# Stack of gated cross-attention, windowed attention, expert and Fourier filter layers

A Trainium2 kernel in raw Bass, and a series of changes to it. Each change is traced through the code, then its result is given.

The kernel keeps the activations of 16 sequences in the SBUF tensor `X` and runs a chain of layers over them, each in one or more `Phase` blocks, each of which owns its buffers and semaphores and ends with `sem_clear` and an all-engine barrier. Within a phase each engine in use runs its own instruction stream, mostly over the sequences through `run_pipeline` or `each_round`, with stages offset against each other and many buffers indexed by the sequence parity `s.p`. In `window_attention` the Tensor engine forms queries, keys, values, scores and outputs in PSUM, Scalar does copies, squares and exponentials, Vector does norms, rotations and reductions, and GpSimd does the roots and half of the rotation. A producing instruction, or the last of a group, increments a semaphore, and its consumer waits for a count that is mostly computed from the sequence number `s.n`. The helper `after` guards buffer reuse by waiting for the earlier sequence's reader, and it skips the first sequences, which have no such reader.

## The inputs

The reference program's inputs, by name, type and shape:

~~~text
x: float32 [16, 128, 256]
ctx_1024: float32 [16, 128, 256]
mask_Bx1xSxS2_ik1: int32 [16, 1, 128, 128]
g_xattn: float32 [4]
g_ffn: float32 [4]
L0_xattn_W_q: float32 [256, 256]
L0_xattn_b_q: float32 [256]
L0_xattn_W_k: float32 [256, 256]
L0_xattn_b_k: float32 [256]
L0_xattn_W_v: float32 [256, 256]
L0_xattn_b_v: float32 [256]
L0_xattn_W_o: float32 [256, 256]
L0_xattn_b_o: float32 [256]
L0_ffn_gate_w: float32 [16, 256]
L0_ffn_w1: float32 [16, 256, 128]
L0_ffn_w3: float32 [16, 256, 128]
L0_ffn_w2: float32 [16, 128, 256]
L1_xattn_W1: float32 [256, 256]
L1_xattn_b1: float32 [256]
L1_xattn_W2: float32 [256, 256]
L1_xattn_b2: float32 [256]
L1_xattn_gamma: float32 [256]
L1_xattn_beta: float32 [256]
L1_ffn_wqkv: float32 [2, 256, 1536]
L1_ffn_q_scale: float32 [2, 64]
L1_ffn_k_scale: float32 [2, 64]
L1_ffn_wo: float32 [2, 512, 256]
L1_ffn_ln_g: float32 [2, 256]
L1_ffn_ln_b: float32 [2, 256]
L1_ffn_w1: float32 [2, 256, 1364]
L1_ffn_b1: float32 [2, 1364]
L1_ffn_w2: float32 [2, 682, 256]
L1_ffn_b2: float32 [2, 256]
L2_xattn_W_kv: float32 [256, 512]
L2_xattn_W_q: float32 [256, 256]
L2_xattn_W_proj: float32 [256, 256]
L2_xattn_b_proj: float32 [256]
L2_ffn_gate_w: float32 [16, 256]
L2_ffn_w1: float32 [16, 256, 256]
L2_ffn_w2: float32 [16, 256, 256]
L2_ffn_shared_gu: float32 [512, 256]
L2_ffn_shared_down: float32 [256, 256]
L3_xattn_Wq: float32 [256, 256]
L3_xattn_bq: float32 [256]
L3_xattn_Wk: float32 [256, 256]
L3_xattn_bk: float32 [256]
L3_xattn_Wv: float32 [256, 256]
L3_xattn_bv: float32 [256]
L3_xattn_Wo: float32 [256, 256]
L3_xattn_bo: float32 [256]
L3_xattn_phase: float32 [16, 1, 1]
L3_ffn_w_freq_real: float32 [256, 256]
L3_ffn_w_freq_imag: float32 [256, 256]
L3_ffn_bias: float32 [256]
~~~

## The kernel

This version passes the check below. Parts that the changes do not touch are left out, as marked.

~~~python
from contextlib import ExitStack
import numpy as np
import concourse.bass as bass
from concourse import mybir
P = 128
NB, S, D = 16, 128, 256
KC = D // P
E, TOPK = 16, 4
GT = 512
NG = NB * S // GT
TPG = GT // P
H16, DH = 16, 16
LH, LD = 8, 64
INNER = LH * LD
HID = int(D * 4 * 2 / 3)
F32 = mybir.dt.float32
BF16 = mybir.dt.bfloat16
I32 = mybir.dt.int32
ALU = mybir.AluOpType
ACT = mybir.ActivationFunctionType
AXX = mybir.AxisListType.X
UNIT_GLU, UNIT_ONE = 3 * D, 2 * D
# ... lines 23 to 28 left out
ARENA = 2 * L1F + MLP1
MLP1_AT = 2 * L1F
assert L2F <= ARENA and L0F <= MLP1_AT
HEADS_W = 4 * KC * D
SLOT = HEADS_W + 6 + D
C_IDENT, C_PARITY, C_SHIFT, C_CAUSAL, C_ROPE = 0, P, 3 * P, 4 * P, 5 * P
CONSTS = C_ROPE + 4 * LD
COLS1X, ROWS1X = 3 * KC, 3 * D
COLS1F, ROWS1F = 2 * KC + 2 * UNITS1, D + 2 * LD
class Step:
    def __init__(self, n, parity, half):
        self.n, self.p, self.h = n, parity, half
def run_pipeline(eng, pieces, count=NB):
    low, high = min(off for _, off in pieces), max(off for _, off in pieces)
# ... lines 43 to 62 left out
def at(fn, g):
    return lambda s: fn(s, g)
def after(eng, sem, value, s=None, first=0):
    if s is not None and isinstance(s.n, int) and s.n < first:
        return
    if isinstance(value, int) and value <= 0:
        return
    eng.wait_ge(sem, value)
def last(s):
    return isinstance(s.n, int) and s.n == NB - 1
def seq(t, s):
    if isinstance(s.n, int):
        return t[:, s.n, :]
    return t[:, bass.ds(s.n, 1), :].rearrange("p a d -> p (a d)")
class Phase:
# ... lines 78 to 80 left out
    def __enter__(self):
        return self
    def sb(self, name, shape, dt=F32):
        return self.ctx.enter_context(self.nc.sbuf_tensor(f"{self.name}_{name}", shape, dt))
    def ps(self, name, shape, dt=F32):
        return self.ctx.enter_context(self.nc.psum_tensor(f"{self.name}_{name}", shape, dt))
    def sem(self, name):
        s = self.ctx.enter_context(self.nc.semaphore(f"{self.name}_{name}"))
# ... lines 89 to 94 left out
    def __exit__(self, kind, *rest):
        if kind is None:
            self.work.close()
            for s in self.sems:
                self.nc.gpsimd.sem_clear(s)
            self.nc.all_engine_barrier()
            self.ctx.close()
class Core:
    def __init__(self, nc, ctx, dram):
        self.nc, self.dram = nc, dram
        def sb(name, shape, dt=F32):
            return ctx.enter_context(nc.sbuf_tensor(name, shape, dt))
# ... lines 107 to 124 left out
        self.loaded = {n: ctx.enter_context(nc.semaphore(f"loaded_{n}")) for n in names}
        self.s_gate = ctx.enter_context(nc.semaphore("gates_ready"))
# ... lines 127 to 135 left out
            for a in range(0, n, n // 4):
                self.dma(eng, name, self.arena[:, a:a + n // 4], d[f"w_{name}"][:, a:a + n // 4])
        elif name == "L1x":
            self.dma(eng, name, self.arena[:, MLP1_AT:MLP1_AT + MLP1], d["w_L1x"])
            self.dma(eng, name, self.vec1x[:, 0:COLS1X], d["col_L1x"])
            self.dma(eng, name, self.vec1x[:, COLS1X:], d["row_L1x"].partition_broadcast(P))
        elif name == "ctx":
            for b in range(0, NB, NB // 4):
                some = slice(b, b + NB // 4)
                self.dma(eng, name, self.ctxT[:, some], d["ctxT"][some].rearrange("b p k t -> p b k t"))
                self.dma(eng, name, self.ctx[:, some], d["ctx"][some].rearrange("b t d -> t b d"))
        elif name == "L3f":
            self.dma(eng, name, self.arena[:, 0:3 * KC * D], d["dft"])
            self.dma(eng, name, self.arena[:, 3 * KC * D:5 * KC * D], d["w_L3f"])
            self.dma(eng, name, self.arena[:, 5 * KC * D:5 * KC * D + D], d["row_L3f"].partition_broadcast(P))
        else:
            i = int(name[-1])
            self.dma(eng, name, self.arena[:, i * L1F:(i + 1) * L1F], d[f"w_{name}"])
            self.dma(eng, name, self.vec1f[:, i, 0:COLS1F], d[f"col_{name}"])
            self.dma(eng, name, self.vec1f[:, i, COLS1F:], d[f"row_{name}"].partition_broadcast(P))
    def wait(self, eng, name):
        n = {"L0x": 2, "L2x": 2, "L3x": 2, "L0f": 4, "L2f": 4, "const": 4, "ctx": 8}.get(name, 3)
        eng.wait_ge(self.loaded[name], 16 * n)
class Chain:
    def __init__(self, eng, sem, base=0):
        self.eng, self.sem, self.base, self.n = eng, sem, base, 0
    def __call__(self, ins, wait=True):
        ins.then_inc(self.sem, 1)
        self.n += 1
        if wait:
            self.eng.wait_ge(self.sem, self.base + self.n)
MAGIC = float(0x5F3759DF)
def guess_rsqrt(vec, y, v):
    return vec.tensor_scalar(y.bitcast(I32), v.bitcast(I32), -0.5, MAGIC, ALU.mult, ALU.add)
def rsqrt(vec, link, y, v, t):
    link(guess_rsqrt(vec, y, v))
    for _ in range(3):
        link(vec.tensor_tensor(t, y, y, ALU.mult))
        link(vec.tensor_tensor(t, t, v, ALU.mult))
        link(vec.tensor_scalar(t, t, -0.5, 1.5, ALU.mult, ALU.add))
        link(vec.tensor_tensor(y, y, t, ALU.mult))
def finish_stats(nc, link, c, groups, eps):
    v = nc.vector
    parts = c.stats[:, :, 0:3 * groups].rearrange("p b (g s) -> p b g s", s=3)
    means, m2 = parts[:, :, :, 1], parts[:, :, :, 2]
    dev, var, t = c.dev[:, :, 0:groups], c.var[:, :], c.tmp[:, :]
    link(v.tensor_reduce(c.mean[:, :], means, AXX, ALU.add))
    link(v.tensor_scalar(c.mean[:, :], c.mean[:, :], 1.0 / groups, None, ALU.mult))
    link(v.tensor_tensor(dev, means, c.mean[:, :].unsqueeze(2).broadcast_to([P, NB, groups]), ALU.subtract))
    link(v.tensor_tensor(dev, dev, dev, ALU.mult))
    link(v.tensor_reduce(t, dev, AXX, ALU.add))
    link(v.tensor_reduce(var, m2, AXX, ALU.add))
    link(v.tensor_scalar(var, var, 1.0 / D, eps, ALU.mult, ALU.add))
    link(v.scalar_tensor_tensor(var, t, 1.0 / groups, var, ALU.mult, ALU.add))
    rsqrt(v, link, c.rstd[:, :], var, t)
def normalize(nc, c, dst, src, s):
    return nc.vector.tensor_scalar(dst, src, per_seq(c.mean, s), per_seq(c.rstd, s), ALU.subtract, ALU.mult)
def dram_seq(t, s, form):
    return t[s.n] if isinstance(s.n, int) else t[bass.ds(s.n, 1)].rearrange(form)
def per_seq(t, s):
    return t[:, s.n:s.n + 1] if isinstance(s.n, int) else t[:, bass.ds(s.n, 1)]
def each_round(pieces, first=-2, final=NB + 2):
    for t in range(first, final):
        for fn, off in pieces:
            if 0 <= t + off < NB:
                fn(Step(t + off, (t + off) % 2, (t + off) // 2))
def heads_attention(nc, c, name, gate, mask=None, loads=()):
    with Phase(nc, name) as ph:
        W = c.slot[:, 0:HEADS_W].rearrange("p (m k n) -> p m k n", m=4, k=KC)
        wq, wk, wv, wo = W[:, 0], W[:, 1], W[:, 2], W[:, 3]
        cols = c.slot[:, HEADS_W:HEADS_W + 6]
        bq, bk, bv, bo = cols[:, 0:2], cols[:, 2:4], cols[:, 4:6], c.slot[:, HEADS_W + 6:SLOT]
        hn = ph.sb("hn", [P, 2, D])
        hT, cT, qT, kc = (ph.sb(n, [P, 2, KC, P]) for n in ("hT", "cT", "qT", "kc"))
        kEO = ph.sb("kEO", [P, 2, KC, 2, P])
        vx = ph.sb("vx", [P, 2, H16, 32])
        pr = ph.sb("pr", [P, 2, 4, 512])
        nmx = ph.sb("nmx", [P, 2, H16])
        pT = ph.sb("pT", [P, 4, 512])
        oS = ph.sb("oS", [P, 4, P])
        rs = ph.sb("rs", [P, H16])
        on, oT = ph.sb("on", [P, D]), ph.sb("oT", [P, KC, P])
        bvb = ph.sb("bvb", [P, KC, P])
# ... lines 219 to 233 left out
        def _(sp):
            if mask is not None:
                sp.dma_start(mi[:, :, :], mask.rearrange("b q k -> q b k")).then_inc(s_mi, 16)
            for load in loads:
                load(sp)
            def context_in(s):
                after(sp, s_V, s.n - 1)
                sp.dma_start(cT[:, s.p], c.dram["ctxT"][s.n]).then_inc(s_ctx[s.p], 16)
            each_round([(context_in, 1)])
        @block.gpsimd
        def _(pool):
            nc.gpsimd.memset(vx[:, :, :, :], 0.0).then_inc(s_zero, 1)
            pool.wait_ge(s_zero, 1)
            nc.gpsimd.memset(vx[:, :, :, DH:DH + 1], 1.0).then_inc(s_zero, 1)
            pool.wait_ge(c.s_gate, 1)
            pool.wait_ge(s_b, 4)
            nc.gpsimd.tensor_scalar(gbo[:, :], gbo[:, :], c.gates[:, gate:gate + 1], None, ALU.mult).then_inc(s_bias, 1)
            pool.wait_ge(s_bias, 1)
            def keys(s):
                pool.wait_ge(s_kc, s.n + 1)
                for eo in range(2):
                    ins = nc.gpsimd.tensor_tensor(kEO[:, s.p, :, eo], kc[:, s.p],
                                                  c.parity[:, eo, :].unsqueeze(1).broadcast_to([P, KC, P]), ALU.mult)
                ins.then_inc(s_k, 1)
            def output_bias(s):
                pool.wait_ge(s_ln, s.n + 1)
                nc.gpsimd.tensor_tensor(seq(c.X, s), seq(c.X, s), gbo[:, :], ALU.add).then_inc(s_xb, 1)
            each_round([(output_bias, 0), (keys, 1)])
        @block.tensor
# ... lines 263 to 309 left out
            def values_in(s):
                after(pe, s_pT0, 2 * s.n - 2)
                for k in range(KC):
                    mm = nc.tensor.matmul(psP[:, 0, 0:D], cT[:, s.p, k], wv[:, k], start=(k == 0), stop=(k == KC - 1))
                mm.then_inc(s_V, 1)
# ... lines 315 to 381 left out
        def _(dve):
# ... lines 383 to 387 left out
            ins.then_inc(s_b, 1)
            finish_stats(nc, Chain(dve, s_fin), c, 2, 1e-5)
            if mask is not None:
                dve.wait_ge(s_mi, 16)
# ... lines 392 to 396 left out
            def rows(s):
                after(dve, s_T, s.n - 1)
                normalize(nc, c, hn[:, s.p], seq(c.X, s), s).then_inc(s_ln, 1)
# ... lines 400 to 410 left out
            def values_in(s):
                dve.wait_ge(s_V, s.n + 1)
                after(dve, s_pv, s.n * 4 - 4)
                nc.vector.tensor_copy(vx[:, s.p, :, 0:DH], psP[:, 0, 0:D].rearrange("p (h d) -> p h d", h=H16)).then_inc(s_vx, 1)
# ... lines 415 to 444 left out
def tokens_in(nc, c, name, xT, src, affine=None, gate_w=None, scores_dram=None, shift=False, loads=()):
    with Phase(nc, name) as ph:
# ... lines 447 to 461 left out
        def _(sp):
            for load in loads:
                load(sp)
            if routed:
                sp.wait_ge(s_wo, 4)
                sp.dma_start(scores_dram, wT[:, :, :].rearrange("e b t -> e (b t)")).then_inc(s_sc, 16)
                sp.wait_ge(s_sc, 16)
# ... lines 469 to 529 left out
        def _(dve):
            c.wait(dve, "const")
            if shift:
                dve.wait_ge(s_lg, 1)
                nc.vector.tensor_copy(c.stats[:, :, 6:12], psL[:, 0, 0:NB * 6].rearrange("p (b s) -> p b s", b=NB)).then_inc(s_sh, 1)
                dve.wait_ge(s_sh, 1)
            finish_stats(nc, Chain(dve, s_fin), c, 4 if shift else 2, 1e-5)
            def rows(s):
                after(dve, s_T, s.n - 1, s, 2)
                if not shift:
                    normalize(nc, c, hn[:, s.p], seq(src, s), s).then_inc(s_ln, 1)
                    return
                normalize(nc, c, hn[:, s.p, 0:P], seq(src, s)[:, 0:P], s).then_inc(s_ln, 1)
                dve.wait_ge(s_lg, s.n + 2)
                normalize(nc, c, hn[:, s.p, P:D], psL[:, s.p, 0:P], s).then_inc(s_ln, 1)
# ... lines 545 to 548 left out
            if routed:
                dve.wait_ge(s_lgo, NB)
                routing(nc, dve, Chain(dve, s_r), s_e, lg, sel, eq, run, run2, top, red)
def routing(nc, dve, link, s_e, lg, sel, eq, run, run2, top, red):
    v = nc.vector
# ... lines 554 to 581 left out
ROUTING_STEPS = 5 + NB + 3 + 8 + 8
def units(nc, c, name, weights, xT, plan, func, gate, scores_dram=None, bias=None, row=None, state=None,
          into_x=True, loads=()):
    U = len(plan)
    assert U % 2 == 0
    scored = [u for u, (_, _, e) in enumerate(plan) if e is not None]
    last_use = {plan[u][2]: u for u in scored}
    with Phase(nc, name) as ph:
        RING = 4
# ... lines 591 to 612 left out
        def _(sp):
            for load in loads:
                load(sp)
            if not scored:
                return
            def scores_in(n):
                for e in range(E):
                    if e >= RING:
                        ready(sp, s_act, n, last_use[e - RING], 0)
                    else:
                        ready(sp, s_act, n, last_use[e - RING + E] - U, 0)
                    sp.dma_start(sc[:, e % RING], wide(scores_dram[e:e + 1], n).rearrange("a t -> (a t)").partition_broadcast(P)) \
                      .then_inc(s_sc[e % RING], 16)
            groups(sp, scores_in)
# ... lines 627 to 651 left out
        def _(act):
            c.wait(act, weights)
            def group(n):
                for u in range(U):
                    ready(act, s_gu, n, u, 0)
                    ready(act, s_act, n, u, 2)
                    b = {} if bias is None else {"bias": bias[0][:, u:u + 1]}
                    nc.scalar.activation(sg[:, u % 2], psG[:, u % 2], func, **b).then_inc(s_sg, 1)
            groups(act, group)
        @block.vector
        def _(dve):
# ... lines 663 to 665 left out
            def group(n):
                ups = 0
                for u, (_, has_up, e) in enumerate(plan):
                    hidden, score = act_[:, u % 2], None
                    if e is not None:
# ... lines 671 to 689 left out
                for j in range(TPG):
# ... lines 691 to 695 left out
                    else:
                        link = Chain(dve, s_y, n * (per * TPG) + per * j)
                        y = yt[:, j % 2]
                        if into_x:
# ... lines 700 to 710 left out
def single_attention(nc, c, Y, gate, loads=()):
    W = c.arena[:, MLP1_AT:MLP1_AT + MLP1].rearrange("p (m k n) -> p m k n", m=2, k=KC)
    b1, gamma_c, beta_c = (c.vec1x[:, i * KC:(i + 1) * KC] for i in range(3))
    gamma, beta, b2 = (c.vec1x[:, COLS1X + i * D:COLS1X + (i + 1) * D] for i in range(3))
    with Phase(nc, "L1x_attend") as ph:
# ... lines 716 to 724 left out
        def _(sp):
            for load in loads:
                load(sp)
        @block.gpsimd
        def _(pool):
            def keep(s):
                pool.wait_ge(s_ln, s.n + 1)
                nc.gpsimd.tensor_copy(seq(Y, s), hn[:, s.p]).then_inc(s_kept, 1)
            run_pipeline(pool, [(keep, 1)])
        @block.tensor
# ... lines 735 to 758 left out
        def _(act):
            def rows(s):
                act.wait_ge(s_T, s.n + 1)
                after(act, s_S, s.n - 1, s, 2)
                nc.scalar.activation(hT[:, s.p].rearrange("p k t -> p (k t)"), psT[:, s.p, 0:D], ACT.Copy).then_inc(s_hT, 1)
            def exps(s):
                act.wait_ge(s_sub, s.n + 1)
                after(act, s_rs, s.n - 1, s, 2)
                nc.scalar.activation(pr[:, s.p], pr[:, s.p], ACT.Exp, scale=1.0 / 16, accum_out=sm[:, s.p:s.p + 1]).then_inc(s_exp, 1)
            def turned(s):
                act.wait_ge(s_pt, s.n + 1)
                after(act, s_v, s.n - 1, s, 2)
                nc.scalar.activation(pT[:, s.p], psP[:, s.p, 0:P], ACT.Copy).then_inc(s_pT, 1)
            run_pipeline(act, [(turned, -1), (rows, 1), (exps, 0)])
        @block.vector
        def _(dve):
            finish_stats(nc, Chain(dve, s_fin), c, 2, 1e-5)
            def rows(s):
                after(dve, s_T, s.n - 1, s, 2)
                after(dve, s_kept, s.n - 1, s, 2)
                normalize(nc, c, hn[:, s.p], seq(c.X, s), s).then_inc(s_ln, 1)
# ... lines 780 to 800 left out
    with Phase(nc, "L1x_mlp") as ph:
# ... lines 802 to 806 left out
        block = ph.block()
        @block.gpsimd
        def _(pool):
            c.wait(pool, "L1x")
            nc.gpsimd.tensor_tensor(bb[:, :], beta, b2, ALU.add).then_inc(s_bb, 1)
            pool.wait_ge(s_bb, 1)
            def affine(s):
                pool.wait_ge(s_ln, s.n + 1)
                after(pool, s_xb, s.n - 1, s, 2)
                nc.gpsimd.tensor_tensor(xg[:, s.p], xn[:, s.p], gamma, ALU.mult).then_inc(s_g, 1)
                pool.wait_ge(s_g, s.n + 1)
                nc.gpsimd.tensor_tensor(seq(Y, s), xg[:, s.p], bb[:, :], ALU.add).then_inc(s_xb, 1)
            run_pipeline(pool, [(affine, 1)])
        @block.tensor
# ... lines 821 to 844 left out
        def _(act):
            c.wait(act, "L1x")
            def rows(s):
                act.wait_ge(s_T, s.n + 1)
                after(act, s_H, s.n - 1, s, 2)
                for k in range(KC):
                    ins = nc.scalar.activation(x1T[:, s.p, k], psT[:, s.p, k * P:(k + 1) * P], ACT.Identity,
                                               scale=gamma_c[:, k:k + 1], bias=beta_c[:, k:k + 1])
                ins.then_inc(s_x1T, 1)
            def hidden(s):
                act.wait_ge(s_H, s.n + 1)
                after(act, s_o, s.n - 1, s, 2)
                for k in range(KC):
                    nc.scalar.activation(h1T[:, s.p, k], psH[:, s.p, k * P:(k + 1) * P], ACT.Relu, bias=b1[:, k:k + 1]).then_inc(s_h1, 1)
            run_pipeline(act, [(hidden, 0), (rows, 1)])
        @block.vector
        def _(dve):
            c.wait(dve, "L1x")
            finish_stats(nc, Chain(dve, s_fin), c, 2, 1e-6)
            def rows(s):
                after(dve, s_g, s.n - 1, s, 2)
                after(dve, s_T, s.n - 1, s, 2)
                normalize(nc, c, xn[:, s.p], seq(Y, s), s).then_inc(s_ln, 1)
            def add(s):
                dve.wait_ge(s_o, s.n + 1)
                dve.wait_ge(s_xb, s.n + 1)
                nc.vector.tensor_tensor(seq(Y, s), psO[:, s.p, 0:D], seq(Y, s), ALU.add).then_inc(s_y, 1)
                dve.wait_ge(s_y, s.n + 1)
                nc.vector.bn_stats(seq(c.stats, s)[:, 0:6], seq(Y, s))
            run_pipeline(dve, [(rows, 1), (add, -1)])
    with Phase(nc, "L1x_last") as ph:
        xn = ph.sb("xn", [P, 2, D])
        x2, x3 = ph.sb("x2", [P, 2, D]), ph.sb("x3", [P, 2, D])
        s_fin, s_ln, s_g, s_b, s_x = ph.semaphores("fin ln g b x")
        block = ph.block()
        @block.gpsimd
        def _(pool):
            def affine(s):
                pool.wait_ge(s_ln, s.n + 1)
                after(pool, s_b, s.n - 1, s, 2)
                nc.gpsimd.tensor_tensor(x2[:, s.p], xn[:, s.p], gamma, ALU.mult).then_inc(s_g, 1)
                pool.wait_ge(s_g, s.n + 1)
                after(pool, s_x, s.n - 1, s, 2)
                nc.gpsimd.tensor_tensor(x3[:, s.p], x2[:, s.p], beta, ALU.add).then_inc(s_b, 1)
            run_pipeline(pool, [(affine, 1)])
        @block.vector
        def _(dve):
            finish_stats(nc, Chain(dve, s_fin), c, 2, 1e-6)
            def rows(s):
                after(dve, s_g, s.n - 1, s, 2)
                normalize(nc, c, xn[:, s.p], seq(Y, s), s).then_inc(s_ln, 1)
            def add(s):
                dve.wait_ge(s_b, s.n + 1)
                nc.vector.scalar_tensor_tensor(seq(c.X, s), x3[:, s.p], c.gates[:, gate:gate + 1], seq(c.X, s),
                                               ALU.mult, ALU.add).then_inc(s_x, 1)
                dve.wait_ge(s_x, s.n + 1)
                nc.vector.bn_stats(seq(c.stats, s)[:, 0:6], seq(c.X, s))
            run_pipeline(dve, [(rows, 1), (add, -1)])
def window_attention(nc, c, Y, layer, loads=()):
    name = f"L1f{layer}"
    base = layer * L1F
    wqkv = c.arena[:, base:base + WQKV].rearrange("p (k n) -> p k n", k=KC)
    wo = c.arena[:, base + WQKV:base + WQKV + WO1].rearrange("p (k n) -> p k n", k=INNER // P)
    scales = c.vec1f[:, layer, COLS1F + D:COLS1F + D + 2 * LD].rearrange("p (w d) -> p w d", w=2)
    HALF = LD // 2
    with Phase(nc, name + "_attend") as ph:
        hn = ph.sb("hn", [P, 2, D])
        hT = ph.sb("hT", [P, 2, KC, P])
        sq = ph.sb("sq", [P, 2 * INNER])
        ss, rn = ph.sb("ss", [P, 2, 2 * LH]), ph.sb("rn", [P, 2, 2 * LH])
        root_c = ph.sb("root_c", [P, 2 * LH])
        qn = ph.sb("qn", [P, 2, LH, LD])
        rot, cosd = ph.sb("rot", [P, 2, LH, LD]), ph.sb("cosd", [P, 2, LH, LD])
        qr = ph.sb("qr", [P, 2, LH, LD])
        cosT, sinT = ph.sb("cosT", [P, 2, LD]), ph.sb("sinT", [P, 2, LD])
        qT, kT = ph.sb("qT", [P, 2, 4, P]), ph.sb("kT", [P, 2, 4, P])
        vx = ph.sb("vx", [P, 2, LH, LD + 1])
        pr = ph.sb("pr", [P, 2, 2, 512])
        mx = ph.sb("mx", [P, 2, 2, 4])
        pT = ph.sb("pT", [P, 2, 512])
        rs = ph.sb("rs", [P, 2, 4])
        on, oT = ph.sb("on", [P, INNER]), ph.sb("oT", [P, 4, P])
        psQ = ph.ps("psQ", [P, 2, 512])
        psP = ph.ps("psP", [P, 2, 512])
        psS = ph.ps("psS", [P, 2, 512])
        psB = ph.ps("psB", [P, 2, 512])
        (s_fin, s_one, s_tab, s_ln, s_y, s_T, s_hT, s_qk, s_v, s_sq, s_ss, s_rn, s_qn, s_cos, s_rot, s_qr,
         s_qkT, s_qT, s_kT, s_vx, s_S, s_mx, s_exp, s_pt, s_ptA, s_ptV, s_pv, s_rs, s_on, s_ot, s_oT,
         s_out, s_x) = ph.semaphores(
            "fin ones tab ln y T hT qk v sq ss rn qn cos rot qr qkT qT kT vx S mx exp pt ptA ptV pv rs on ot oT out x")
        SCALE = 8.0
        def halves(t):
            return t[:, :, :, :].rearrange("p w h (i d) -> p w i h d", i=2)
        block = ph.block()
        @block.sync
        def _(sp):
            for load in loads:
                load(sp)
        @block.gpsimd
        def _(pool):
            nc.gpsimd.memset(vx[:, :, :, LD:LD + 1], 1.0).then_inc(s_one, 1)
            nc.gpsimd.memset(hT[:, :, 1, 0:1], 0.0).then_inc(s_one, 1)
            nc.gpsimd.memset(root_c[:, :], -0.5).then_inc(s_one, 1)
            pool.wait_ge(s_one, 3)
            def rows(s):
                if layer == 0:
                    pool.wait_ge(s_ln, s.n + 1)
                    nc.gpsimd.tensor_copy(seq(Y, s), hn[:, s.p]).then_inc(s_y, 1)
                else:
                    after(pool, s_T, s.n - 1, s, 2)
                    nc.gpsimd.tensor_copy(hn[:, s.p], seq(Y, s)).then_inc(s_y, 1)
            def roots(s):
                pool.wait_ge(s_ss, s.n * 2 + 2)
                after(pool, s_qn, s.n * 2 - 2, s, 2)
                nc.gpsimd.tensor_tensor(rn[:, s.p], ss[:, s.p], root_c[:, :], ALU.pow).then_inc(s_rn, 1)
            def rotate(s):
                pool.wait_ge(s_qn, s.n * 2 + 2)
                pool.wait_ge(s_tab, TABLE_STEPS)
                after(pool, s_qr, s.n, s, 1)
                for i, o in ((0, 1), (1, 0)):
                    nc.gpsimd.tensor_tensor(halves(rot)[:, :, i], halves(qn)[:, :, o],
                                            sinT[:, :, i * HALF:(i + 1) * HALF].unsqueeze(2).broadcast_to([P, 2, LH, HALF]),
                                            ALU.mult).then_inc(s_rot, 1)
            run_pipeline(pool, [(rows, 0 if layer == 0 else 1), (roots, 0), (rotate, 0)])
        @block.tensor
        def _(pe):
            c.wait(pe, name)
            pe.wait_ge(s_one, 2)
            def turn_in(s):
                pe.wait_ge(s_ln if layer == 0 else s_y, s.n + 1)
                after(pe, s_on, s.n * 2 - 4, s, 3)
                for k in range(KC):
                    mm = nc.tensor.transpose(psB[:, 1, k * P:(k + 1) * P], hn[:, s.p, k * P:(k + 1) * P], c.ident)
                mm.then_inc(s_T, 1)
            def product(out, s, j, done):
                for k in range(KC):
                    mm = nc.tensor.matmul(out, hT[:, s.p, k], wqkv[:, k, j * INNER:(j + 1) * INNER],
                                          start=(k == 0), stop=(k == KC - 1))
                mm.then_inc(done, 1)
            def queries_keys(s):
                pe.wait_ge(s_hT, s.n + 1)
                for j in range(2):
                    after(pe, s_qn, s.n * 2 - 1 + j, s, 1)
                    product(psQ[:, j], s, j, s_qk)
            def values_in(s):
                after(pe, s_exp, s.n * 2 - 3, s, 2)
                product(psS[:, 0], s, 2, s_v)
            def turn(s):
                pe.wait_ge(s_qr, s.n + 1)
                after(pe, s_ptA, s.n, s, 1)
                after(pe, s_ptV, s.n, s, 1)
                for w in range(2):
                    for k in range(4):
                        mm = nc.tensor.transpose(psP[:, w, k * P:(k + 1) * P],
                                                 qr[:, w].rearrange("p h d -> p (h d)")[:, k * P:(k + 1) * P], c.ident)
                    mm.then_inc(s_qkT, 1)
# ... lines 1001 to 1011 left out
                    for k in range(4):
                        mm = nc.tensor.matmul(psS[:, r, k * P:(k + 1) * P], qT[rows, s.p, k], kT[rows, s.p, k],
                                              start=False, stop=True, skip_group_check=True)
                    mm.then_inc(s_S, 1)
            def values(s):
                for r in range(2):
                    pe.wait_ge(s_exp, s.n * 2 + r + 1)
                    for k in range(4):
                        mm = nc.tensor.transpose(psP[:, r, k * P:(k + 1) * P], pr[:, s.p, r, k * P:(k + 1) * P], c.ident)
                    mm.then_inc(s_pt, 1)
                for r in range(2):
                    pe.wait_ge(s_ptV if r else s_ptA, s.n + 1)
                    if r == 0:
                        after(pe, s_x, s.n, s, 1)
                    for k in range(4):
                        mm = nc.tensor.matmul(psB[:, r, k * 65:k * 65 + 65], pT[:, r, k * P:(k + 1) * P], vx[:, s.p, 2 * k + r],
                                              start=True, stop=True)
                    mm.then_inc(s_pv, 1)
            def turn_out(s):
                pe.wait_ge(s_on, s.n * 2 + 2)
                for k in range(4):
                    mm = nc.tensor.transpose(psS[:, 1, k * P:(k + 1) * P], on[:, k * P:(k + 1) * P], c.ident)
                mm.then_inc(s_ot, 1)
            def output(s):
                pe.wait_ge(s_oT, s.n + 1)
                for k in range(4):
                    mm = nc.tensor.matmul(psB[:, 0, 0:D], oT[:, k], wo[:, k], start=(k == 0), stop=(k == 3))
                mm.then_inc(s_out, 1)
            run_pipeline(pe, [(queries_keys, 0), (values, -2), (turn, -1), (values_in, 0), (turn_out, -2), (turn_in, 1),
                              (scores, -1), (output, -2)])
        @block.scalar
        def _(act):
            act.wait_ge(s_one, 2)
            def rows(s):
                act.wait_ge(s_T, s.n + 1)
                after(act, s_v, s.n - 1, s, 2)
                nc.scalar.activation(hT[:, s.p, 0], psB[:, 1, 0:P], ACT.Copy)
                nc.scalar.activation(hT[:, s.p, 1, 1:P], psB[:, 1, P:2 * P - 1], ACT.Copy).then_inc(s_hT, 1)
            def squares(s):
                for w in range(2):
                    act.wait_ge(s_qk, s.n * 2 + w + 1)
                    after(act, s_ss, s.n * 2, s, 1)
                    nc.scalar.activation(sq[:, w * INNER:(w + 1) * INNER], psQ[:, w], ACT.Square).then_inc(s_sq, 1)
            def values_in(s):
                act.wait_ge(s_v, s.n + 1)
                after(act, s_pv, s.n * 2 - 2, s, 2)
                nc.scalar.activation(vx[:, s.p, :, 0:LD], psS[:, 0].rearrange("p (h d) -> p h d", h=LH), ACT.Copy).then_inc(s_vx, 1)
            def turn(s):
                for w, (to, done) in enumerate(((qT, s_qT), (kT, s_kT))):
                    act.wait_ge(s_qkT, s.n * 2 + w + 1)
                    after(act, s_S, s.n * 2 - 2, s, 2)
                    nc.scalar.activation(to[:, s.p].rearrange("p k t -> p (k t)"), psP[:, w], ACT.Copy).then_inc(done, 1)
            def softmax(s):
                after(act, s_pt, s.n * 2 - 2, s, 2)
                for r in range(2):
                    act.wait_ge(s_mx, s.n * 2 + r + 1)
                    for k in range(4):
                        ins = nc.scalar.activation(pr[:, s.p, r, k * P:(k + 1) * P], psS[:, r, k * P:(k + 1) * P], ACT.Exp,
                                                   bias=mx[:, s.p, r, k:k + 1])
                    ins.then_inc(s_exp, 1)
            def values(s):
                act.wait_ge(s_pt, s.n * 2 + 1)
                after(act, s_pv, s.n * 2 - 1, s, 1)
                nc.scalar.activation(pT[:, 0], psP[:, 0], ACT.Copy).then_inc(s_ptA, 1)
            def output(s):
                act.wait_ge(s_ot, s.n + 1)
                after(act, s_out, s.n, s, 1)
                nc.scalar.activation(oT[:, :, :].rearrange("p k t -> p (k t)"), psS[:, 1], ACT.Copy).then_inc(s_oT, 1)
            run_pipeline(act, [(squares, 0), (values, -2), (turn, -1), (values_in, 0), (output, -2), (rows, 1), (softmax, -1)])
        @block.vector
        def _(dve):
            c.wait(dve, name)
            v = nc.vector
            link = Chain(dve, s_tab)
            rope = c.rope.rearrange("p (t w d) -> p t w d", t=2, w=2)
            link(v.tensor_tensor(cosT[:, :, :], rope[:, 0], scales, ALU.mult), wait=False)
            for i, o in ((0, 1), (1, 0)):
                link(v.tensor_tensor(sinT[:, :, i * HALF:(i + 1) * HALF], rope[:, 1, :, i * HALF:(i + 1) * HALF],
                                     scales[:, :, o * HALF:(o + 1) * HALF], ALU.mult), wait=(i == 1))
            link(v.tensor_scalar(cosT[:, 0], cosT[:, 0], SCALE, None, ALU.mult), wait=False)
            link(v.tensor_scalar(sinT[:, 0], sinT[:, 0], SCALE, None, ALU.mult))
            if layer == 0:
                finish_stats(nc, Chain(dve, s_fin), c, 2, 1e-5)
            def rows(s):
                after(dve, s_T, s.n - 1, s, 2)
                after(dve, s_y, s.n - 1, s, 2)
                normalize(nc, c, hn[:, s.p], seq(c.X, s), s).then_inc(s_ln, 1)
            def squares(s):
                dve.wait_ge(s_sq, s.n * 2 + 2)
                after(dve, s_rn, s.n - 1, s, 2)
                nc.vector.tensor_reduce(ss[:, s.p], sq[:, :].rearrange("p (h d) -> p h d", d=LD), AXX, ALU.add).then_inc(s_ss, 1)
                dve.wait_ge(s_ss, s.n * 2 + 1)
                nc.vector.tensor_scalar(ss[:, s.p], ss[:, s.p], 1e-24, None, ALU.max).then_inc(s_ss, 1)
            def norms(s):
                dve.wait_ge(s_rn, s.n + 1)
                after(dve, s_rot, s.n * 2, s, 1)
                after(dve, s_cos, s.n, s, 1)
                for w in range(2):
                    nc.vector.tensor_tensor(qn[:, w], psQ[:, w].rearrange("p (h d) -> p h d", h=LH),
                                            rn[:, s.p, w * LH:(w + 1) * LH].unsqueeze(2).broadcast_to([P, LH, LD]), ALU.mult).then_inc(s_qn, 1)
            def cosines(s):
                dve.wait_ge(s_qn, s.n * 2 + 2)
                after(dve, s_qr, s.n, s, 1)
                nc.vector.tensor_tensor(cosd[:, :, :, :], qn[:, :, :, :], cosT[:, :, :].unsqueeze(2).broadcast_to([P, 2, LH, LD]), ALU.mult).then_inc(s_cos, 1)
            def rotated(s):
                dve.wait_ge(s_rot, s.n * 2 + 2)
                dve.wait_ge(s_cos, s.n + 1)
                after(dve, s_qkT, s.n * 2, s, 1)
                nc.vector.tensor_tensor(qr[:, :, :, :], cosd[:, :, :, :], rot[:, :, :, :], ALU.add).then_inc(s_qr, 1)
            def tops(s):
                after(dve, s_exp, s.n * 2 - 2, s, 2)
                for r in range(2):
                    dve.wait_ge(s_S, s.n * 2 + r + 1)
                    nc.vector.tensor_reduce(mx[:, s.p, r], psS[:, r].rearrange("p (h k) -> p h k", h=4), AXX, ALU.max,
                                            negate=True).then_inc(s_mx, 1)
            def turned(s):
                dve.wait_ge(s_pt, s.n * 2 + 2)
                after(dve, s_pv, s.n * 2, s, 1)
                nc.vector.tensor_copy(pT[:, 1], psP[:, 1]).then_inc(s_ptV, 1)
            def values(s):
                after(dve, s_on, s.n * 2, s, 1)
                for r in range(2):
                    dve.wait_ge(s_pv, s.n * 2 + r + 1)
                    o = psB[:, r, 0:260].rearrange("p (h d) -> p h d", h=4)
                    nc.vector.reciprocal(rs[:, r], o[:, :, LD]).then_inc(s_rs, 1)
                after(dve, s_ot, s.n, s, 1)
                for r in range(2):
                    o = psB[:, r, 0:260].rearrange("p (h d) -> p h d", h=4)
                    dve.wait_ge(s_rs, s.n * 2 + r + 1)
                    nc.vector.tensor_tensor(on[:, :].rearrange("p (h r d) -> p r h d", r=2, d=LD)[:, r], o[:, :, 0:LD],
                                            rs[:, r].unsqueeze(2).broadcast_to([P, 4, LD]), ALU.mult).then_inc(s_on, 1)
            def output(s):
                dve.wait_ge(s_out, s.n + 1)
                if layer == 0:
                    dve.wait_ge(s_y, s.n + 1)
                nc.vector.tensor_tensor(seq(Y, s), psB[:, 0, 0:D], seq(Y, s), ALU.add).then_inc(s_x, 1)
# ... lines 1148 to 1153 left out
TABLE_STEPS = 5
def turn_by_phase(nc, c):
    W = c.slot[:, 0:HEADS_W].rearrange("p (m k n) -> p m k n", m=4, k=KC)
    with Phase(nc, "L3x_turn") as ph:
# ... lines 1158 to 1164 left out
        def _(sp):
            sp.dma_start(ang[:, 0, :], c.dram["phase"].partition_broadcast(P)).then_inc(s_in, 16)
            sp.dma_start(rows[:, :, :].rearrange("p m d -> p (m d)"), c.dram["bias_L3x"].partition_broadcast(P)).then_inc(s_in, 16)
        @block.scalar
        def _(act):
            act.wait_ge(s_r, 10)
            nc.scalar.activation(ang[:, 4, :], ang[:, 2, :], ACT.Sin)
            nc.scalar.activation(ang[:, 5, :], ang[:, 3, :], ACT.Sin).then_inc(s_sin, 1)
        @block.vector
        def _(dve):
            v = nc.vector
            c.wait(dve, "L3x")
            dve.wait_ge(s_in, 32)
            link = Chain(dve, s_r)
            rounder = float(3 << 22)
            two_pi = 2 * np.pi
# ... lines 1181 to 1210 left out
        def _(pe):
            pe.wait_ge(s_r, 10 + 36)
            for m in range(2):
                for k in range(KC):
                    mm = nc.tensor.transpose(psT[:, 2 * m + k], rows[:, m, k * P:(k + 1) * P], c.ident)
            mm.then_inc(s_T, 1)
def fourier_filter(nc, c, gate, out):
    with Phase(nc, "L3f") as ph:
# ... lines 1219 to 1223 left out
        M = ph.sb("M", [P, KC, D])
# ... lines 1225 to 1231 left out
        def _(sp):
            for b in range(0, NB, 4):
                sp.wait_ge(s_x, b + 4)
                sp.dma_start(out[b:b + 4].rearrange("b p d -> p b d"), c.X[:, b:b + 4, :]).then_inc(s_out, 16)
            sp.wait_ge(s_out, 16 * NB // 4)
        @block.tensor
        def _(pe):
            c.wait(pe, "L3f")
            for part, pairs in enumerate((((0, 0), (1, 1)), ((1, 0), (0, 2)))):
                for o in range(KC):
                    n = 0
# ... lines 1243 to 1272 left out
        def _(act):
            act.wait_ge(s_A, 1)
            for i in range(4):
                nc.scalar.activation(aT[:, i // 2, i % 2], psA[:, i, 0:D], ACT.Copy, scale=1.0 / D).then_inc(s_a, 1)
            act.wait_ge(s_M, 1)
            for o in range(KC):
                nc.scalar.activation(M[:, o], psY[:, o, 0:D], ACT.Copy).then_inc(s_m, 1)
            def turned(s):
                act.wait_ge(s_T, s.n + 1)
                after(act, s_y, s.n - 1, s, 2)
                nc.scalar.activation(hT[:, s.p].rearrange("p k t -> p (k t)"), psT[:, s.p, 0:D], ACT.Copy).then_inc(s_hT, 1)
            run_pipeline(act, [(turned, 1)])
        @block.vector
        def _(dve):
            c.wait(dve, "L3f")
            finish_stats(nc, Chain(dve, s_fin), c, 2, 1e-5)
            def rows(s):
                after(dve, s_T, s.n - 1, s, 2)
                normalize(nc, c, hn[:, s.p], seq(c.X, s), s).then_inc(s_ln, 1)
            def add(s):
                dve.wait_ge(s_y, s.n + 1)
                after(dve, s_x, s.n - 1, s, 2)
                nc.vector.tensor_tensor(yo[:, s.p], psY[:, s.p, 0:D], bias, ALU.add).then_inc(s_yo, 1)
                dve.wait_ge(s_yo, s.n + 1)
                nc.vector.scalar_tensor_tensor(seq(c.X, s), yo[:, s.p], c.gates[:, gate:gate + 1], seq(c.X, s),
                                               ALU.mult, ALU.add).then_inc(s_x, 1)
            run_pipeline(dve, [(rows, 1), (add, -1)])
# ... lines 1300 to 1303 left out
        def _(sp):
            c.dma(sp, "const", c.consts[:, :], d["consts"])
            c.dma(sp, "const", c.gates[:, :], d["gates"].partition_broadcast(P))
            c.dma(sp, "const", c.gatew[:, :].rearrange("p l k e -> p (l k e)"), d["gatew"])
            c.dma(sp, "const", c.X[:, :, :], d["x"].rearrange("b p d -> p b d"))
            for n in ("L0x", "L0f", "L1x"):
                c.load(sp, n)
        @block.scalar
        def _(act):
            c.wait(act, "const")
            nc.scalar.activation(c.gates[:, :], c.gates[:, :], ACT.Tanh).then_inc(c.s_gate, 1)
        @block.vector
        def _(dve):
            c.wait(dve, "const")
            for b in range(NB):
                nc.vector.bn_stats(c.stats[:, b, 0:6], c.X[:, b, :])
            nc.vector.tensor_copy(c.ident16[:, :], c.ident)
            nc.vector.tensor_copy(c.causal[:, :], c.consts[:, C_CAUSAL:C_CAUSAL + P].unsqueeze(1).broadcast_to([P, 4, P]))
def window_layers(nc, c, Y, gate):
    for layer in range(2):
# ... lines 1324 to 1327 left out
        with nc.sbuf_tensor(f"xT_{name}", [P, KC, NB * S], F32) as xT:
# ... lines 1329 to 1332 left out
def expert_layer(nc, c, name, gate, plan, which, loads=()):
    scores = nc.dram_tensor(f"scores_{name}", (E, NB * S), F32).ap()
    with nc.sbuf_tensor(f"xT_{name}", [P, KC, NB * S], F32) as xT:
        tokens_in(nc, c, name + "_in", xT, c.X, gate_w=c.gatew[:, which], scores_dram=scores, loads=loads)
        units(nc, c, name + "_units", name, xT, plan, ACT.Silu, gate, scores_dram=scores)
def flamingo_stack(nc, dram, out):
    with ExitStack() as ctx:
# ... lines 1340 to 1344 left out
        with nc.sbuf_tensor("Y", [P, NB, D], F32) as Y:
            with nc.sbuf_tensor("ctxT", [P, NB, KC, P], F32) as c.ctxT, nc.sbuf_tensor("ctx", [P, NB, D], F32) as c.ctx:
# ... lines 1347 to 1366 left out
def constants():
    parity = (np.arange(P)[:, None] // DH % 2 == np.repeat(np.arange(2), P)[None, :])
    shift = np.eye(P, k=1)
    causal = np.where(np.arange(P)[None, :] > np.arange(P)[:, None], -1e30, 0.0)
    half = np.arange(0, LD, 2, dtype=np.float32)
    inv_freq = np.float32(1) / np.float32(10000) ** (half / np.float32(LD))
    t = np.arange(S, dtype=np.float32)
    freqs = t[:, None] * inv_freq[None, :]
    base = (half + np.float32(0.4 * LD)) / np.float32(1.4 * LD)
    scale = base[None, :] ** ((t - S // 2) / np.float32(64))[:, None]
    cos, sin = np.cos(freqs), np.sin(freqs)
# ... lines 1378 to 1436 left out
def kernel(**inputs):
# ... lines 1438 to 1441 left out
    dram = {k: nc.dram_tensor(f"in_{k}", v.shape, mybir.dt.from_np(v.dtype), kind="ExternalInput").ap()
            for k, v in arrays.items()}
    out = nc.dram_tensor("out_x", (NB, S, D), F32, kind="ExternalOutput").ap()
# ... lines 1445 to 1448 left out
~~~

## The check

Each version is built for the chip and then run in the instruction-level simulator with its race detector on. The run must end, and the outputs must be finite and agree with the reference within bounds. A version can fail by a data race (a PSUM bank conflict among them), a semaphore race, a deadlock, NaN or inf, wrong values, a read of memory that it has not written, or a refusal by the build. The simulator fills memory that was never written with NaN and refuses most reads of bytes that still belong to an earlier tile.

## Change 1, to the kernel above

~~~diff
--- before.py
+++ after.py
@@ -174,6 +174,14 @@
         link(vec.tensor_tensor(t, t, v, ALU.mult))
         link(vec.tensor_scalar(t, t, -0.5, 1.5, ALU.mult, ALU.add))
         link(vec.tensor_tensor(y, y, t, ALU.mult))
+NEWTON_STEPS = 13
+def newton_rsqrt(pool, link, y, v, t, half, three_halves):
+    link(pool.tensor_tensor(v, v, half, ALU.mult))
+    for _ in range(3):
+        link(pool.tensor_tensor(t, y, y, ALU.mult))
+        link(pool.tensor_tensor(t, t, v, ALU.mult))
+        link(pool.tensor_tensor(t, t, three_halves, ALU.add))
+        link(pool.tensor_tensor(y, y, t, ALU.mult))
 def finish_stats(nc, link, c, groups, eps):
     v = nc.vector
     parts = c.stats[:, :, 0:3 * groups].rearrange("p b (g s) -> p b g s", s=3)
@@ -911,8 +919,8 @@
         hn = ph.sb("hn", [P, 2, D])
         hT = ph.sb("hT", [P, 2, KC, P])
         sq = ph.sb("sq", [P, 2 * INNER])
-        ss, rn = ph.sb("ss", [P, 2, 2 * LH]), ph.sb("rn", [P, 2, 2 * LH])
-        root_c = ph.sb("root_c", [P, 2 * LH])
+        ss, rn, tt = ph.sb("ss", [P, 2, 2 * LH]), ph.sb("rn", [P, 2, 2 * LH]), ph.sb("tt", [P, 2 * LH])
+        root_c = ph.sb("root_c", [P, 2, 2 * LH])
         qn = ph.sb("qn", [P, 2, LH, LD])
         rot, cosd = ph.sb("rot", [P, 2, LH, LD]), ph.sb("cosd", [P, 2, LH, LD])
         qr = ph.sb("qr", [P, 2, LH, LD])
@@ -944,8 +952,9 @@
         def _(pool):
             nc.gpsimd.memset(vx[:, :, :, LD:LD + 1], 1.0).then_inc(s_one, 1)
             nc.gpsimd.memset(hT[:, :, 1, 0:1], 0.0).then_inc(s_one, 1)
-            nc.gpsimd.memset(root_c[:, :], -0.5).then_inc(s_one, 1)
-            pool.wait_ge(s_one, 3)
+            for i, value in enumerate((-0.5, 1.5)):
+                nc.gpsimd.memset(root_c[:, i], value).then_inc(s_one, 1)
+            pool.wait_ge(s_one, 4)
             def rows(s):
                 if layer == 0:
                     pool.wait_ge(s_ln, s.n + 1)
@@ -954,9 +963,10 @@
                     after(pool, s_T, s.n - 1, s, 2)
                     nc.gpsimd.tensor_copy(hn[:, s.p], seq(Y, s)).then_inc(s_y, 1)
             def roots(s):
-                pool.wait_ge(s_ss, s.n * 2 + 2)
+                pool.wait_ge(s_ss, s.n * 3 + 3)
                 after(pool, s_qn, s.n * 2 - 2, s, 2)
-                nc.gpsimd.tensor_tensor(rn[:, s.p], ss[:, s.p], root_c[:, :], ALU.pow).then_inc(s_rn, 1)
+                newton_rsqrt(nc.gpsimd, Chain(pool, s_rn, s.n * NEWTON_STEPS), rn[:, s.p], ss[:, s.p], tt[:, :],
+                             root_c[:, 0], root_c[:, 1])
             def rotate(s):
                 pool.wait_ge(s_qn, s.n * 2 + 2)
                 pool.wait_ge(s_tab, TABLE_STEPS)
@@ -1050,7 +1060,7 @@
             def squares(s):
                 for w in range(2):
                     act.wait_ge(s_qk, s.n * 2 + w + 1)
-                    after(act, s_ss, s.n * 2, s, 1)
+                    after(act, s_ss, s.n * 3, s, 1)
                     nc.scalar.activation(sq[:, w * INNER:(w + 1) * INNER], psQ[:, w], ACT.Square).then_inc(s_sq, 1)
             def values_in(s):
                 act.wait_ge(s_v, s.n + 1)
@@ -1098,12 +1108,15 @@
                 normalize(nc, c, hn[:, s.p], seq(c.X, s), s).then_inc(s_ln, 1)
             def squares(s):
                 dve.wait_ge(s_sq, s.n * 2 + 2)
-                after(dve, s_rn, s.n - 1, s, 2)
+                after(dve, s_rn, (s.n - 1) * NEWTON_STEPS, s, 2)
                 nc.vector.tensor_reduce(ss[:, s.p], sq[:, :].rearrange("p (h d) -> p h d", d=LD), AXX, ALU.add).then_inc(s_ss, 1)
-                dve.wait_ge(s_ss, s.n * 2 + 1)
+                dve.wait_ge(s_ss, s.n * 3 + 1)
                 nc.vector.tensor_scalar(ss[:, s.p], ss[:, s.p], 1e-24, None, ALU.max).then_inc(s_ss, 1)
+                dve.wait_ge(s_ss, s.n * 3 + 2)
+                after(dve, s_qn, s.n * 2 - 2, s, 2)
+                guess_rsqrt(nc.vector, rn[:, s.p], ss[:, s.p]).then_inc(s_ss, 1)
             def norms(s):
-                dve.wait_ge(s_rn, s.n + 1)
+                dve.wait_ge(s_rn, (s.n + 1) * NEWTON_STEPS)
                 after(dve, s_rot, s.n * 2, s, 1)
                 after(dve, s_cos, s.n, s, 1)
                 for w in range(2):
~~~

The change replaces the GpSimd `ALU.pow` step in `window_attention` with a Vector `guess_rsqrt` into `rn` refined by `newton_rsqrt` on GpSimd, and recounts `s_ss` and `s_rn`. Two things are to be checked: whether every wait on `s_ss` and `s_rn` matches three and `NEWTON_STEPS` increments per sequence, and whether `rn[:, s.p]` and `ss[:, s.p]` are rewritten only after their earlier readers have finished.

On Vector, `squares` increments `s_ss` at `tensor_reduce`, `tensor_scalar` and `guess_rsqrt`: three per sequence. Its own waits ask for `s.n * 3 + 1` and `s.n * 3 + 2`, GpSimd's `roots` for `s.n * 3 + 3`, and Scalar's `squares` for `s.n * 3`, the total after sequence n-1. `newton_rsqrt` links one multiply and three rounds of four, 13 steps, on a `Chain` based at `s.n * NEWTON_STEPS`; `norms` waits for `(s.n + 1) * NEWTON_STEPS`. The counts agree.

`ss[:, s.p]` was last used by `roots` of n-2, which brings `s_rn` to `(s.n - 1) * NEWTON_STEPS`, awaited before `tensor_reduce`. `rn[:, s.p]` was last read by `norms` of n-2, which brings `s_qn` to 2n-2, awaited before `guess_rsqrt`.

That new wait closes no circle: `dve.wait_ge(s_sq, s.n * 2 + 2)` already needs `queries_keys` of n, which needs `s_qn` at 2n. With `root_c` holding -0.5 and 1.5, each round computes y(1.5 - 0.5vy²), the Newton step for the inverse root.

Verdict: it passes the check.

Result: the version passed the check.

## Change 2, to the kernel above

~~~diff
--- before.py
+++ after.py
@@ -1050,7 +1050,7 @@
             def squares(s):
                 for w in range(2):
                     act.wait_ge(s_qk, s.n * 2 + w + 1)
-                    after(act, s_ss, s.n * 2, s, 1)
+                    after(act, s_ss, s.n * 3, s, 1)
                     nc.scalar.activation(sq[:, w * INNER:(w + 1) * INNER], psQ[:, w], ACT.Square).then_inc(s_sq, 1)
             def values_in(s):
                 act.wait_ge(s_v, s.n + 1)
~~~

The change makes the Scalar engine's `squares` in `window_attention` wait for `s_ss` to reach `s.n * 3` instead of `s.n * 2`. Two things are to be checked: whether `sq` is overwritten only after the previous sequence's `tensor_reduce` has read it, and whether the increments that Vector's `squares` has made to `s_ss` by then can reach the awaited value.

`sq` is a single buffer of `2 * INNER` columns. Scalar's `squares` writes it with two activations per sequence, each incrementing `s_sq`, and Vector's `tensor_reduce` reads it and makes the first increment of `s_ss` for that sequence. The reduce of sequence n-1 therefore brings `s_ss` to 2n-1. The new threshold 3n is above that for every n from 1 on, so no overwrite comes early.

Vector's `squares` increments `s_ss` only twice per sequence, at `tensor_reduce` and at `tensor_scalar`. After sequence 0 the semaphore stands at 2 and `s_sq` stands at 2. For sequence 1 Scalar reaches `after(act, s_ss, s.n * 3, s, 1)` with w = 0 and asks for 3.

The third increment belongs to the `tensor_reduce` of sequence 1. That instruction stands behind `dve.wait_ge(s_sq, s.n * 2 + 2)`, which asks for 4. The missing two increments of `s_sq` are the activations that Scalar is holding. Scalar waits for Vector and Vector for Scalar; `roots` on GpSimd, asking `s_ss` for 4, stops behind them.

Verdict: it deadlocks.

Result: the version deadlocked.

~~~text
DeadlockException: Deadlock detected!
simulate(): machine quiescent with 13 timeline(s) still parked — deadlock:
  Core 0: DVE waits for ACT, ACT waits for DVE.
  The program has branches, so an instruction said to be still to come may never run.
  Core 0: DVE is stuck at I-6788 (TensorReduce, kernel.py:1102): L1f0_attend_sq (Sem210) is 2 and must be >= 4. ACT I-6404 (Activation, kernel.py:1054) would add 1, but ACT is stuck at it; 13 more instructions would add to it.
  Core 0: ACT is stuck at I-6404 (Activation, kernel.py:1054): L1f0_attend_ss (Sem211) is 2 and must be >= 3. DVE I-6788 (TensorReduce, kernel.py:1102) would add 1, but DVE is stuck at it; 13 more instructions would add to it.
  Core 0: PL is stuck at I-5718 (TensorTensor, kernel.py:959): L1f0_attend_ss (Sem211) is 2 and must be >= 4. DVE I-6788 (TensorReduce, k
~~~

## Change 3, on top of change 1

~~~diff
--- before.py
+++ after.py
@@ -1060,7 +1060,7 @@
             def squares(s):
                 for w in range(2):
                     act.wait_ge(s_qk, s.n * 2 + w + 1)
-                    after(act, s_ss, s.n * 3, s, 1)
+                    after(act, s_ss, s.n * 2, s, 1)
                     nc.scalar.activation(sq[:, w * INNER:(w + 1) * INNER], psQ[:, w], ACT.Square).then_inc(s_sq, 1)
             def values_in(s):
                 act.wait_ge(s_v, s.n + 1)
~~~

The change makes the Scalar engine's `squares` wait for `s_ss` to reach `s.n * 2` instead of `s.n * 3`, leaving the three increments per sequence on Vector as they are. Two things are to be checked: whether the awaited count implies that the previous sequence's `tensor_reduce` has finished reading `sq`, and whether the remaining waits on `s_ss` agree with its increments.

The reduce of sequence n-1 is increment 3(n-1)+1 = 3n-2 of `s_ss`. A count of 2n covers it for n = 1 (2 against 1) and n = 2 (4 against 4), but not from n = 3 on (6 against 7). The line just above decides: `act.wait_ge(s_qk, s.n * 2 + w + 1)`. With w = 0 it needs the first `product` of `queries_keys` for sequence n, which the Tensor engine issues only after `s_qn` reaches 2n-1.

Increment 2n-1 of `s_qn` is the first multiply of `norms` for n-1, behind `dve.wait_ge(s_rn, (s.n + 1) * NEWTON_STEPS)`, here 13n. That completes `roots` of n-1, which began after `s_ss` reached 3n. So the reduce has read `sq` before either activation of sequence n writes it.

The other waits on `s_ss` ask for `s.n * 3 + 1`, `s.n * 3 + 2` and `s.n * 3 + 3`, matching the increments at `tensor_reduce`, `tensor_scalar` and `guess_rsqrt`. A lower threshold on Scalar can block nothing that ran before, and every value stays the same.

Verdict: it passes the check.

Result: the version passed the check.
